# A change to a kernel

A Trainium2 kernel in raw Bass. Each change is traced through the code before it is run; then its result is given, and at the end why.

## The inputs

The reference program's inputs, by name, type and shape:

~~~text
x: float32 [8, 128, 256]
ctx_512: float32 [8, 128, 64]
g_xattn: float32 [2]
g_ffn: float32 [2]
L0_ffn_w_gate_up: float32 [1408, 256]
L0_ffn_w_down: float32 [256, 704]
L1_xattn_Wq: float32 [2048, 256]
L1_xattn_w_kc_q: float32 [16, 128, 192]
L1_xattn_w_kc_kv: float32 [16, 128, 64]
L1_xattn_W_qr: float32 [16, 192, 64]
L1_xattn_W_kr: float32 [16, 64, 64]
L1_xattn_Wo: float32 [256, 2048]
L1_ffn_w_up_q: int32 [1024, 256]
L1_ffn_w_up_scale: float32 [1024, 4]
L1_ffn_b_up: float32 [1024]
L1_ffn_w_up_lora_a: float32 [256, 16]
L1_ffn_w_up_lora_b: float32 [16, 1024]
L1_ffn_w_down_q: int32 [256, 1024]
L1_ffn_w_down_scale: float32 [256, 16]
L1_ffn_b_down: float32 [256]
L1_ffn_w_down_lora_a: float32 [1024, 16]
L1_ffn_w_down_lora_b: float32 [16, 256]
~~~

## The kernel

This version passes the check below. Parts that the changes do not touch are left out, as marked.

~~~python
from contextlib import ExitStack
import concourse.bass as bass
import numpy as np
from concourse import mybir
ACT = mybir.ActivationFunctionType
ALU = mybir.AluOpType
X = mybir.AxisListType.X
F32 = mybir.dt.float32
BF16 = mybir.dt.bfloat16
I32 = mybir.dt.int32
P = 128
NB, S, D = 8, 128, 256
DC = D // P
CTX = 64
LN_EPS = 1e-5
HD, KV, G = 8, 8, 4
KP = KV // 2
# ... lines 18 to 22 left out
FI = 704
FO = 2 * FI
OC = FO // P
IC = (FI + P - 1) // P
ILAST = FI - (IC - 1) * P
QMAX = 127.0
MAGIC = 1.5 * 2.0 ** 23
QEPS = 1e-8
H1, DCQ, R = 16, 192, 64
HP = H1 // 2
QT = 4
PT2 = HP // QT
CW = 3 * P
FH = 1024
HC = FH // P
LR = 16
BLK = 64
def stacked_ffn_attention_kernel(nc, x, ctx_kv, g_xattn, g_ffn, w1, w2, wq, kcq, kckv, wqr_t, wkr_t, wo_t,
                                 upq_t, ups_t, b_up, up_a_t, up_b, dnq_t, dns_t, b_dn, dn_a_t, dn_b,
                                 ident_in, cosq, sinq, cosk, sink, out):
    with ExitStack() as stack:
        def sb(name, shape, dt=F32):
            return stack.enter_context(nc.sbuf_tensor(name, shape, dt))
        def psum(name):
            return stack.enter_context(nc.psum_tensor(name, [P, 1024], F32))
        def sem(name):
            return stack.enter_context(nc.semaphore(name))
        PA = [psum("PA0"), psum("PA1")]
        PB = [psum("PB0"), psum("PB1")]
        PAb = [t[:, :].bitcast(BF16) for t in PA]
        PBb = [t[:, :].bitcast(BF16) for t in PB]
        ident = sb("ident", [P, P])
        ident_b = sb("ident_b", [P, P], BF16)
        onesf = sb("onesf", [P, P])
        ones_b = sb("ones_b", [P, P], BF16)
        neghalf = sb("neghalf", [P, 1])
        gx = sb("gx", [P, 2])
        gf = sb("gf", [P, 2])
        tx = sb("tx", [P, 2])
        tf = sb("tf", [P, 2])
        ck = sb("ck", [P, CTX])
        sk = sb("sk", [P, CTX])
        W1T = sb("W1T", [P, DC, FO], BF16)
        w1s_b = sb("w1s_b", [P, FO])
        W2T = sb("W2T", [P, IC, D], BF16)
        w2s_b = sb("w2s_b", [P, D])
        WC = sb("WC", [P, DC, HP * CW])
        M = sb("M", [P, 2, HP, 4, 64])
        N2 = sb("N2", [P, HP, D])
        WU = sb("WU", [P, DC, FH])
        WD = sb("WD", [P, HC, D])
        b3 = sb("b3", [P, FH + D], BF16)
# ... lines 75 to 79 left out
        area1 = take(9216)
# ... lines 81 to 87 left out
        w1_in = area1[:, 0:2816].rearrange("p (c d) -> p c d", c=OC)
        w1q = area1[:, 2816:4224].bitcast(BF16).rearrange("p (c d) -> p c d", c=OC)
        w2_in = area1[:, 4224:5632].rearrange("p (c d) -> p c d", c=2)
        w2q = area1[:, 5632:6336].bitcast(BF16).rearrange("p (c d) -> p c d", c=2)
        diag = area1[:, 6336:8000].rearrange("p (c d) -> p c d", c=OC + 2)
# ... lines 93 to 98 stand in the diff
        fold = [take(4096), take(4096)]
        late = [0]
        def share():
# ... lines 102 to 108 stand in the diff
        xT3 = rest[:, 1024:1408].rearrange("p (c s) -> p c s", s=P)
        xT4 = rest[:, 1408:1664].rearrange("p (c s) -> p c s", s=P)
        hqT = rest[:, 1664:2048].bitcast(BF16).rearrange("p (c s) -> p c s", s=P)
        xqT = rest[:, 2048:2176].bitcast(BF16).rearrange("p (c s) -> p c s", s=P)
        hq = rest[:, 2176:2528].bitcast(BF16)
        xq = rest[:, 2528:2656].bitcast(BF16)
# ... lines 115 to 120 stand in the diff
        ld_b = small[64:64 + LR, FH:FH + D]
        x0 = sb("x0", [P, D])
        xr = sb("xr", [P, D])
        ctx0 = sb("ctx0", [P, CTX])
        xh1 = sb("xh1", [P, HQ, HD])
# ... lines 126 to 145 left out
        nm1 = sb("nm1", [P, 8, H1], BF16)
        mT1 = sb("mT1", [3 * H1, P], BF16)
        rs1 = sb("rs1", [P, H1])
        w1c = sb("w1c", [P, 3, OC])
        w2c = sb("w2c", [P, 3, 2])
        st = [sb(f"st{n}", [P, 7]) for n in range(4)]
        mv = [sb(f"mv{n}", [P, 2]) for n in range(4)]
# ... lines 153 to 159 stand in the diff
        pool_setup, dve_setup, gates_ready = sem("pool_setup"), sem("dve_setup"), sem("gates_ready")
# ... lines 161 to 167 stand in the diff
        k_part, sk_ready, v_ready = many("k_part", 4), sem("sk_ready"), sem("v_ready")
        qT_full, kT_full, qst_ready, kst_ready = sem("qT_full"), sem("kT_full"), sem("qst_ready"), sem("kst_ready")
        s0_full, max0_done = many("s0_full", KP), many("max0_done", KP)
        nm0_ready, mT0_full, mT0_ready = sem("nm0_ready"), sem("mT0_full"), sem("mT0_ready")
        s0T_full, exp0_done = many("s0T_full", KP), many("exp0_done", KP)
        pv0_full, ot_ready, oT_full = sem("pv0_full"), sem("ot_ready"), sem("oT_full")
        x1_ready = sem("x1_ready")
        xq_ready = sem("xq_ready")
        xqT_full, xqT_ready, gate_full, up_full = sem("xqT_full"), sem("xqT_ready"), sem("gate_full"), sem("up_full")
        gs_ready, us_ready, th_ready = sem("gs_ready"), sem("us_ready"), sem("th_ready")
        hq_ready = sem("hq_ready")
        hqT_full, hqT_ready, dn0_full = sem("hqT_full"), sem("hqT_ready"), sem("dn0_full")
# ... lines 180 to 189 left out
        up1_full, h2T_ready, y_full, y_ready = many("up1_full", 2), many("h2T_ready", 2), sem("y_full"), sem("y_ready")
# ... lines 191 to 210 left out
        def heads_in(hg):
            a = fold[hg // 2][:, (hg % 2) * 1792:(hg % 2 + 1) * 1792]
# ... lines 213 to 219 stand in the diff
        def pairs(tile):
            return tile[:, 0:PT2 * CW].rearrange("p (a c) -> p a c", a=PT2)
# ... lines 222 to 266 stand in the diff
                for u in used:
                    wait(sp, u, value(sp, n))
                sp.dma_start(dst[:], batch(dram, n)).then_inc(s, 16)
            def maxima0(n):
                wait(sp, mT0_ready, value(sp, n + 1))
                for e in range(2):
                    sp.dma_start(Qst[64 * e + KROWS:64 * e + MROWS, :, :], mT0[48 * e:48 * e + 48, :]).then_inc(l_mrow0, 16)
# ... lines 274 to 285 stand in the diff
            def step(i, a, f, q):
                load(xr, x, i, l_xr, x1_ready)
                load(ctx1, ctx_kv, i, l_ctx1, kr_ready)
                if q:
                    load(x0, x, i + 2, l_x0, sq_ready)
                if a:
                    maxima0(i + 1)
                if q:
                    load(ctx0, ctx_kv, i + 2, l_ctx0, v_ready, sk_ready)
                maxima1(i)
            schedule_q(sp, before, step, lambda: None)
        @block.gpsimd
        def _(pool):
            nc.gpsimd.memset(ones_b[:], 1.0).then_inc(pool_setup, 1)
            nc.gpsimd.memset(onesf[:], 1.0).then_inc(pool_setup, 1)
            nc.gpsimd.memset(neghalf[:], -0.5).then_inc(pool_setup, 1)
            nc.gpsimd.memset(Sq[:, :, KROWS:64], 0.0).then_inc(pool_setup, 1)
            nc.gpsimd.memset(Sk[:, :, MROWS:64], 0.0).then_inc(pool_setup, 1)
            nc.gpsimd.memset(Sk[:, :, KROWS:MROWS], 1.0).then_inc(pool_setup, 1)
# ... lines 305 to 313 stand in the diff
            slots = Sk[:, :, 0:KROWS].rearrange("p k (a b d) -> p k a b d", a=2, b=3)
            cv = ctx0[:].rearrange("p (k d) -> p k d", d=HD)
            twice = [P, KV, 2, HD]
            one = onesf[:, 0:KV * HD].rearrange("p (k d) -> p k d", d=HD)
            one2 = onesf[:].rearrange("p (k b d) -> p k b d", b=2, d=HD)
            def keys0(n):
                t, v = value(pool, n), value(pool, n + 1)
                wait(pool, l_ctx0, value(pool, 16 * n + 16))
                wait(pool, kT_full, t)
                nc.gpsimd.tensor_tensor(slots[:, :, :, 0, :], cv.unsqueeze(2).broadcast_to(twice), one2, ALU.mult).then_inc(k_part[0], 1)
                nc.gpsimd.tensor_tensor(slots[:, :, 1, 2, :], cv, one, ALU.mult)
                wait(pool, k_part[0], v)
                nc.gpsimd.tensor_tensor(rk1[:], cv, slots[:, :, 0, 0, :], ALU.subtract).then_inc(k_part[1], 1)
                wait(pool, k_part[1], v)
                nc.gpsimd.tensor_tensor(slots[:, :, :, 1, :], rk1[:].unsqueeze(2).broadcast_to(twice), one2, ALU.mult).then_inc(k_part[2], 1)
                wait(pool, k_part[2], v)
                nc.gpsimd.tensor_tensor(rk2[:], rk1[:], slots[:, :, 0, 1, :], ALU.subtract).then_inc(k_part[3], 1)
                wait(pool, k_part[3], v)
                nc.gpsimd.tensor_tensor(slots[:, :, 0, 2, :], rk2[:], one, ALU.mult).then_inc(sk_ready, 1)
            def values0(n):
                wait(pool, pv0_full, value(pool, n))
                nc.gpsimd.tensor_tensor(Vaug[:, :, 0:HD], cv, one, ALU.mult).then_inc(v_ready, 1)
            def keys1(n):
                v = value(pool, n + 1)
                wait(pool, l_ctx1, value(pool, 16 * n + 16))
                nc.gpsimd.tensor_tensor(kt1[:], ctx1[:], ck[:], ALU.mult).then_inc(kr_part[0], 1)
                nc.gpsimd.tensor_tensor(kt2[:, 0:32], ctx1[:, 32:64], sk[:, 0:32], ALU.mult)
                nc.gpsimd.tensor_tensor(kt2[:, 32:64], ctx1[:, 0:32], sk[:, 32:64], ALU.mult).then_inc(kr_part[1], 1)
                wait(pool, kr_part[0], v)
                wait(pool, kr_part[1], v)
                wait(pool, pv1_full[1], value(pool, n))
# ... lines 345 to 355 stand in the diff
                keys1(i)
                if f:
                    power(3, u)
                power(2, v)
                if q:
                    power(0, x)
                    keys0(i + 2)
                    values0(i + 2)
# ... lines 364 to 391 stand in the diff
                nc.scalar.copy(dst[:, :, 0, :], src[:, :, 0, :])
# ... lines 393 to 400 stand in the diff
            def queries0(v):
                wait(act, qT_full, v)
                nc.scalar.copy(Qst, PAb[0][:, 0:2048].rearrange("p (b s) -> p b s", s=P)).then_inc(qst_ready, 1)
            def maxima0(v):
                wait(act, mT0_full, v)
                nc.scalar.copy(mT0[:], PAb[0][0:3 * HQ, 0:P]).then_inc(mT0_ready, 1)
            def exp0(v, kp):
                wait(act, s0T_full[kp], v)
                nc.scalar.activation(PT[:, kp, :], PA[(kp + 1) % 2][:], ACT.Exp, scale=SC0).then_inc(exp0_done[kp], 1)
# ... lines 410 to 418 left out
            def hidden0(v):
                wait(act, hqT_full, v)
                nc.scalar.copy(hqT[:, 0:IC - 1, :], PBb[0][:, 1024:1024 + (IC - 1) * P].rearrange("p (c s) -> p c s", s=P))
                nc.scalar.copy(hqT[0:ILAST, IC - 1, :], PBb[0][0:ILAST, 1024 + (IC - 1) * P:1024 + IC * P]).then_inc(hqT_ready, 1)
# ... lines 423 to 438 left out
            def ffn_tokens1(v):
                wait(act, xT4_full, v)
                nc.scalar.copy(xT4, PB[0][:, 512:512 + DC * P].rearrange("p (c s) -> p c s", s=P)).then_inc(xT4_ready, 1)
            def relu1(v, half):
                wait(act, up1_full[half], v)
                nc.scalar.activation(h2T[:, 4 * half:4 * half + 4, :],
                                     PB[1][:, 512 * half:512 * half + 512].rearrange("p (c s) -> p c s", s=P),
                                     ACT.Relu).then_inc(h2T_ready[half], 1)
            def batch(dram, n):
                return (dram[n] if isinstance(n, int) else dram[bass.ds(n, 1)].rearrange("b s d -> (b s) d"))
            def store(n):
# ... lines 450 to 463 stand in the diff
                tokens0(v)
                if f:
                    contexts1(u)
                tanh0(v)
                if a:
                    keys0(w)
                hidden0(v)
                if a:
                    queries0(w)
                if f:
                    ffn_tokens1(u)
                    relu1(u, 0)
                tokens1(v)
                if f:
                    relu1(u, 1)
                queries1(v, 0)
                queries1(v, 1)
                queries1(v, 2)
                if a:
                    maxima0(w)
                queries1(v, 3)
                if a:
                    for kp in range(KP):
                        exp0(w, kp)
                maxima1(v)
                if f:
                    store(i - 1)
# ... lines 491 to 498 left out
            schedule(act, before, step, after)
            act.wait_ge(stored, 16 * (NB + 1))
# ... lines 501 to 541 stand in the diff
                nc.vector.tensor_copy(dst[:, :, 0, :], src[:, :, 0, :])
# ... lines 543 to 566 stand in the diff
                wait(dve, dve_link, linked[0] + linked[1])
            def normalise(n, v, src, parts):
                y0, ve, a, b, y1 = rv[n][:, 1:2], rv[n][:, 0:1], rv[n][:, 2:3], rv[n][:, 3:4], rv[n][:, 4:5]
                link(nc.vector.bn_stats(st[n][:, 0:6], src))
                nc.vector.memset(st[n][:, 6:7], 0.0)
                link(nc.vector.bn_aggr(mv[n][:], st[n][:, 0:6]))
                nc.vector.tensor_scalar(ve, mv[n][:, 1:2], LN_EPS, None, ALU.add).then_inc(ln_ve[n], 1)
# ... lines 574 to 606 left out
            def maxima0(v):
                for kp in range(KP):
                    wait(dve, max0_done[kp], v)
                mx, r1, r2 = (t[:].rearrange("p (e h) -> p e h", e=2) for t in (mx0, mr1, mr2))
                minus_parts(mx, lambda c: nm0[:, :, c, :], r1, r2, nm0_ready)
# ... lines 612 to 631 left out
            def hidden0(v):
                wait(dve, gate_full, v)
                nc.vector.scalar_tensor_tensor(gs, PA[0][:, 0:FI], qx[:, 1:2], w1s_b[:, 0:FI], ALU.mult, ALU.mult).then_inc(gs_ready, 1)
                wait(dve, up_full, v)
                nc.vector.scalar_tensor_tensor(us, PA[1][:, 0:FI], qx[:, 3:4], w1s_b[:, FI:FO], ALU.mult, ALU.mult).then_inc(us_ready, 1)
                wait(dve, gs_ready, v)
                wait(dve, us_ready, v)
                link(nc.vector.tensor_tensor(gu, gs, us, ALU.mult))
                wait(dve, th_ready, v)
                link(nc.vector.scalar_tensor_tensor(hm, th, 1.0, gu, ALU.add, ALU.mult))
                scale_of(hm, qh)
                link(nc.vector.tensor_scalar(us, hm, qh[:, 2:3], MAGIC, ALU.mult, ALU.add))
                nc.vector.tensor_scalar(hq, us, MAGIC, None, ALU.subtract).then_inc(hq_ready, 1)
# ... lines 645 to 669 left out
            def contexts1(v, e):
# ... lines 671 to 673 left out
                nc.vector.tensor_tensor(cx.rearrange("p (a e) c -> p a e c", e=2)[:, :, e, :], o[:, :, 0:CTX],
                                        rs1[:, e * HP:(e + 1) * HP].unsqueeze(2).broadcast_to([P, HP, CTX]),
                                        ALU.mult).then_inc(cx_ready[e], 1)
            def residual2(v):
                wait(dve, y_ready, v)
                wait(dve, o1_full, v)
                nc.vector.scalar_tensor_tensor(x3, PB[1][:, 0:D], tx[:, 1:2], x2, ALU.mult, ALU.add).then_inc(x3_ready, 1)
# ... lines 681 to 683 left out
            def result(v):
                wait(dve, y_full, v)
                wait(dve, stored, value(dve, 16 * v))
# ... lines 687 to 696 stand in the diff
            def step(i, a, f, q):
# ... lines 698 to 700 left out
                    linked[0] = value(dve, first + (i - 1) * LINKS)
# ... lines 702 to 707 stand in the diff
                hidden0(v)
# ... lines 709 to 740 left out
            schedule_q(dve, before, step, after)
        @block.tensor
# ... lines 743 to 769 stand in the diff
                    if hg:
                        pe.wait_ge(fold_taken[c], hg)
# ... lines 772 to 779 stand in the diff
                    for a in range(4):
                        p = pg * 4 + a
                        q0 = p * CW
                        o = PB[cs][:, a * 256:(a + 1) * 256]
                        k0, k1 = wkrT[r, 2 * p * R:(2 * p + 1) * R], wkrT[r, (2 * p + 1) * R:(2 * p + 2) * R]
                        mm(o[:, 0:64], wqrT[r, q0:q0 + P], k0)
                        mm(o[0:64, 64:128], wqrT[r, q0 + P:q0 + 192], k0)
# ... lines 787 to 814 stand in the diff
                wait(pe, sk_ready, v)
                for b in range(KP):
                    ins = nc.tensor.transpose(PAb[1][:, 1024 + b * P:1024 + (b + 1) * P], Sk[:, 2 * b:2 * b + 2, :].rearrange("p h c -> p (h c)"),
                                              ident_b[:])
                ins.then_inc(kT_full, 1)
                wait(pe, sq_ready, v)
# ... lines 821 to 837 left out
            def maxima0(v):
                wait(pe, nm0_ready, v)
                nc.tensor.transpose(PAb[0][0:3 * HQ, 0:P], nm0[:].rearrange("p e c h -> p (e c h)"), ident_b[:]).then_inc(mT0_full, 1)
# ... lines 841 to 850 left out
            def values0(v):
                wait(pe, v_ready, v)
                wait(pe, exp0_done[2], v)
                wait(pe, exp0_done[3], v)
                for k in range(KV):
                    j = 32 * (k % 4)
                    ins = mm(PA[1][j:j + 32, (k // 4) * 512:(k // 4 + 1) * 512], Vaug[:, k, :], PT[:, k // 2, (k % 2) * 512:(k % 2 + 1) * 512])
                ins.then_inc(pv0_full, 1)
# ... lines 859 to 868 left out
            def gate_up0(v):
                wait(pe, xqT_ready, v)
                for half, full in ((0, gate_full), (1, up_full)):
                    for a, b in ((0, 512), (512, FI)):
# ... lines 873 to 880 stand in the diff
                ins.then_inc(hqT_full, 1)
            def down0(v):
                wait(pe, hqT_ready, v)
                for c in range(IC):
# ... lines 885 to 963 left out
            def up1(v, half):
# ... lines 965 to 971 left out
                ins.then_inc(up1_full[half], 1)
            def down1(v, half, after_scores):
# ... lines 974 to 979 left out
                for k in range(4 * half, 4 * half + 4):
                    mm(y, h2T[:, k, :], WD[:, k, :], k == 0, False)
# ... lines 982 to 999 stand in the diff
                    values1(u, 1)
# ... lines 1001 to 1004 left out
                if a:
# ... lines 1006 to 1012 stand in the diff
                if f:
# ... lines 1014 to 1065 left out
def rope_constants():
    sin, cos = rope_table(S, DCQ)
    half = DCQ // 2
# ... lines 1069 to 1075 left out
def kernel(x, ctx_512, g_xattn, g_ffn, L0_ffn_w_gate_up, L0_ffn_w_down, L1_xattn_Wq, L1_xattn_w_kc_q, L1_xattn_w_kc_kv,
# ... lines 1077 to 1083 left out
    half = DCQ // 2
    wqr_swapped = np.concatenate([wqr[:, half:], wqr[:, :half]], axis=1)
    cosq, sinq, cosk, sink = rope_constants()
# ... lines 1087 to 1106 left out
~~~

## The check

Each version is built for the chip and then run in the instruction-level simulator with its race detector on. The run must end, and the outputs must be finite and agree with the reference within bounds. A version can fail by a data race, a semaphore race, a deadlock, NaN or inf, wrong values, a read of memory that it has not written, or a refusal by the build. The simulator fills memory that was never written with NaN and refuses most reads of bytes that still belong to an earlier tile. The race detector takes semaphore waits and drains, with what follows from them, as order. Queue order serves between TensorE's matmuls and transposes, except in the row-tile case below; on another engine it does not order a compute instruction's write after an earlier compute instruction's read, whatever the distance. It also counts as data races, when nothing orders them, two engines on one PSUM bank and 32-partition quadrant, reads included; two matmuls from different row tiles of one tiling mode into one bank and quadrant; and two Pool instructions in which different Q7 cores both read or both write the same 16 partitions, the cores being counted from each operand's start partition. A wait on an engine's compute instruction covers its earlier compute instructions. Most reads of SBUF or PSUM bytes last written under another tensor's name are refused, padding included.

## Change 1, to the kernel above

~~~diff
--- before.py
+++ after.py
@@ -93,6 +93,7 @@
         area0 = take(7168)
         PT = area0[:, 0:4096].rearrange("p (k c) -> p k c", k=KP)
         OT = area0[:, 4096:5120].rearrange("p (k c) -> p k c", k=2)
+        rq1, rq2 = (area0[:, 4096 + i * D:4096 + (i + 1) * D].rearrange("p (h d) -> p h d", d=HD) for i in range(2))
         Sq = area0[:, 5120:6144].bitcast(BF16).rearrange("p (h c) -> p h c", h=HQ)
         Qst = area0[:, 6144:7168].bitcast(BF16).rearrange("p (b s) -> p b s", b=KP * G)
         gs, us, th, gu, hm = (area0[:, i * FI:(i + 1) * FI] for i in range(5))
@@ -102,7 +103,6 @@
             late[0] += D
             return fold[0][:, late[0] - D:late[0]]
         at0, x1, xh2, xqm, dn0, x2, xh3, x3, xh4, yo = (share() for _ in range(10))
-        rq1, rq2 = (share().rearrange("p (h d) -> p h d", d=HD) for _ in range(2))
         cq, sq = fold[0][:, 3072:3072 + CW], fold[0][:, 3072 + CW:3072 + 2 * CW]
         rest = fold[1]
         Mrow = rest[:, 0:1024].bitcast(BF16).rearrange("p (h s) -> p h s", h=H1)
@@ -115,6 +115,7 @@
         small = take(1920)
         b_in = small[0:3, 0:FH + D]
         bs = small[0:3, FH + D:].bitcast(BF16)
+        b_part = sb("b_part", [3, FH + D], BF16)
         lu_a = small[32:32 + LR, 0:D]
         lu_b = small[32:32 + LR, D:D + FH]
         ld_a = small[64:64 + LR, 0:FH]
@@ -153,7 +154,7 @@
         rv = [sb(f"rv{n}", [P, 5]) for n in range(4)]
         def many(name, n):
             return [sem(f"{name}{i}") for i in range(n)]
-        l_const, l_w1, l_w2, l_small = sem("l_const"), sem("l_w1"), sem("l_w2"), sem("l_small")
+        l_ident, l_const, l_w1, l_w2, l_small = sem("l_ident"), sem("l_const"), sem("l_w1"), sem("l_w2"), sem("l_small")
         l_heads, l_rope, l_out, l_up, l_dn = many("l_heads", 4), sem("l_rope"), many("l_out", 2), sem("l_up"), sem("l_dn")
         l_x0, l_xr, l_tables, l_ctx0, l_ctx1, l_mrow0, l_mrow1, stored = (sem("l_x0"), sem("l_xr"), sem("l_tables"), sem("l_ctx0"), sem("l_ctx1"), sem("l_mrow0"),
                                                           sem("l_mrow1"), sem("stored"))
@@ -161,7 +162,7 @@
         w1q_ready, w2q_ready, diag_ready = sem("w1q_ready"), sem("w2q_ready"), sem("diag_ready")
         ffn0_full, ffn0_taken = sem("ffn0_full"), sem("ffn0_taken")
         fold_full, fold_taken, fold_lora = many("fold_full", 2), many("fold_taken", 2), sem("fold_lora")
-        lora_added = sem("lora_added")
+        lora_added, bias_link = sem("lora_added"), sem("bias_link")
         ln_ve, ln_pow = many("ln_ve", 4), many("ln_pow", 4)
         dve_link = sem("dve_link")
         sq_ready = sem("sq_ready")
@@ -213,7 +214,7 @@
             return (a[:, 0:1024].rearrange("p (h d) -> p h d", h=4), a[:, 1024:1792].rearrange("p (h q) -> p h q", h=4))
         wqrT, wkrT = fold[0][:, 0:HP * CW], fold[0][:, HP * CW:HP * CW + H1 * R]
         def out_in(c):
-            a = fold[1 - c]
+            a = area1[:, 4096 + c * 2560:4096 + (c + 1) * 2560]
             return (a[:, 0:2048].rearrange("p (h d) -> p h d", h=8), a[:, 2048:2560].rearrange("p (h d) -> p h d", h=8))
         upq, ups = fold[1][:, 0:2048].bitcast(I32), fold[1][:, 2048:4096]
         dnq, dns = fold[0][:, 0:2048].bitcast(I32), fold[0][:, 2048:4096]
@@ -222,45 +223,6 @@
         block = stack.enter_context(nc.Block())
         @block.sync
         def _(sp):
-            for dst, src in ((ident, ident_in), (ck, cosk), (sk, sink)):
-                sp.dma_start(dst[:], src).then_inc(l_const, 16)
-            for dst, src in ((gx, g_xattn), (gf, g_ffn)):
-                sp.dma_start(dst[:], src.partition_broadcast(P)).then_inc(l_const, 16)
-            sp.dma_start(w1_in, w1.rearrange("(c p) d -> p c d", p=P)).then_inc(l_w1, 16)
-            sp.dma_start(w2_in, w2.rearrange("(c p) d -> p c d", p=P)).then_inc(l_w2, 16)
-            for hg in range(4):
-                a, b = heads_in(hg)
-                sp.dma_start(a, wq[hg * 512:(hg + 1) * 512, :].rearrange("(h k) d -> k h d", k=P)).then_inc(l_heads[hg], 16)
-                sp.dma_start(b, kcq[hg * 4:(hg + 1) * 4].rearrange("h k q -> k h q")).then_inc(l_heads[hg], 16)
-            for dst, src in ((lu_a, up_a_t), (lu_b, up_b), (ld_a, dn_a_t), (ld_b, dn_b)):
-                sp.dma_start(dst, src).then_inc(l_small, 16)
-            sp.dma_start(b_in[:, 0:FH], b_up.partition_broadcast(3)).then_inc(l_small, 16)
-            sp.dma_start(b_in[:, FH:FH + D], b_dn.partition_broadcast(3)).then_inc(l_small, 16)
-            sp.wait_ge(fold_full[0], 2)
-            sp.wait_ge(fold_full[1], 2)
-            sp.dma_start(wqrT, wqr_t).then_inc(l_rope, 16)
-            sp.dma_start(wkrT[0:64, :], wkr_t).then_inc(l_rope, 16)
-            sp.dma_start(wkrT[64:128, :], wkr_t).then_inc(l_rope, 16)
-            def load_out(c):
-                a, b = out_in(c)
-                sp.dma_start(a, wo_t[:, c * 8:(c + 1) * 8, :]).then_inc(l_out[c], 16)
-                sp.dma_start(b, kckv[c * 8:(c + 1) * 8].rearrange("h k q -> k h q")).then_inc(l_out[c], 16)
-            sp.wait_ge(fold_full[0], 4)
-            sp.wait_ge(fold_full[1], 4)
-            load_out(0)
-            sp.wait_ge(fold_full[0], 6)
-            sp.wait_ge(fold_full[1], 6)
-            load_out(1)
-            sp.wait_ge(fold_full[0], 7)
-            sp.dma_start(upq.rearrange("p (c h) -> p c h", c=DC), upq_t.rearrange("(c p) h -> p c h", p=P)).then_inc(l_up, 16)
-            for blk in range(D // BLK):
-                sp.dma_start(ups[(blk % 2) * BLK:(blk % 2 + 1) * BLK, (blk // 2) * FH:(blk // 2 + 1) * FH],
-                             ups_t[blk].partition_broadcast(BLK)).then_inc(l_up, 16)
-            sp.wait_ge(fold_full[1], 7)
-            sp.dma_start(dnq.rearrange("p (c d) -> p c d", c=HC), dnq_t.rearrange("(c p) d -> p c d", p=P)).then_inc(l_dn, 16)
-            for b in range(2):
-                sp.dma_start(dns[b * BLK:(b + 1) * BLK, :].rearrange("p (c d) -> p c d", c=HC),
-                             dns_t.rearrange("(c b) d -> b c d", b=2)[b].partition_broadcast(BLK)).then_inc(l_dn, 16)
             def batch(dram, n):
                 return (dram[n] if isinstance(n, int) else dram[bass.ds(n, 1)].rearrange("b s d -> (b s) d"))
             def load(dst, dram, n, s, *used):
@@ -274,12 +236,53 @@
             def maxima1(n):
                 wait(sp, mT1_ready, value(sp, n + 1))
                 sp.dma_start(Mrow[0:3, :, :], mT1[:]).then_inc(l_mrow1, 16)
+            def load_heads(hg):
+                a, b = heads_in(hg)
+                sp.dma_start(a, wq[hg * 512:(hg + 1) * 512, :].rearrange("(h k) d -> k h d", k=P)).then_inc(l_heads[hg], 16)
+                sp.dma_start(b, kcq[hg * 4:(hg + 1) * 4].rearrange("h k q -> k h q")).then_inc(l_heads[hg], 16)
+            def folded(n):
+                sp.wait_ge(fold_full[0], n)
+                sp.wait_ge(fold_full[1], n)
             def before():
                 load(x0, x, 0, l_x0)
                 load(ctx0, ctx_kv, 0, l_ctx0)
+                sp.dma_start(ident[:], ident_in).then_inc(l_ident, 16)
+                load_heads(0)
+                sp.dma_start(w1_in, w1.rearrange("(c p) d -> p c d", p=P)).then_inc(l_w1, 16)
+                load_heads(1)
+                for dst, src in ((ck, cosk), (sk, sink)):
+                    sp.dma_start(dst[:], src).then_inc(l_const, 16)
+                for dst, src in ((gx, g_xattn), (gf, g_ffn)):
+                    sp.dma_start(dst[:], src.partition_broadcast(P)).then_inc(l_const, 16)
+                load_heads(2)
                 load(x0, x, 1, l_x0, sq_ready)
+                load_heads(3)
+                sp.dma_start(w2_in, w2.rearrange("(c p) d -> p c d", p=P)).then_inc(l_w2, 16)
+                folded(2)
+                sp.dma_start(wqrT, wqr_t).then_inc(l_rope, 16)
+                sp.dma_start(wkrT[0:64, :], wkr_t).then_inc(l_rope, 16)
+                sp.dma_start(wkrT[64:128, :], wkr_t).then_inc(l_rope, 16)
+                maxima0(0)
                 load(ctx0, ctx_kv, 1, l_ctx0, v_ready, sk_ready)
-                maxima0(0)
+                for dst, src in ((lu_a, up_a_t), (lu_b, up_b), (ld_a, dn_a_t), (ld_b, dn_b)):
+                    sp.dma_start(dst, src).then_inc(l_small, 16)
+                sp.dma_start(b_in[:, 0:FH], b_up.partition_broadcast(3)).then_inc(l_small, 16)
+                sp.dma_start(b_in[:, FH:FH + D], b_dn.partition_broadcast(3)).then_inc(l_small, 16)
+                folded(4)
+                sp.dma_start(upq.rearrange("p (c h) -> p c h", c=DC), upq_t.rearrange("(c p) h -> p c h", p=P)).then_inc(l_up, 16)
+                for blk in range(D // BLK):
+                    sp.dma_start(ups[(blk % 2) * BLK:(blk % 2 + 1) * BLK, (blk // 2) * FH:(blk // 2 + 1) * FH],
+                                 ups_t[blk].partition_broadcast(BLK)).then_inc(l_up, 16)
+                folded(6)
+                sp.dma_start(dnq.rearrange("p (c d) -> p c d", c=HC), dnq_t.rearrange("(c p) d -> p c d", p=P)).then_inc(l_dn, 16)
+                for b in range(2):
+                    sp.dma_start(dns[b * BLK:(b + 1) * BLK, :].rearrange("p (c d) -> p c d", c=HC),
+                                 dns_t.rearrange("(c b) d -> b c d", b=2)[b].partition_broadcast(BLK)).then_inc(l_dn, 16)
+                sp.wait_ge(ffn0_full, 6)
+                for c in range(2):
+                    a, b = out_in(c)
+                    sp.dma_start(a, wo_t[:, c * 8:(c + 1) * 8, :]).then_inc(l_out[c], 16)
+                    sp.dma_start(b, kckv[c * 8:(c + 1) * 8].rearrange("h k q -> k h q")).then_inc(l_out[c], 16)
                 sp.wait_ge(lora_added, 4)
                 sp.dma_start(cq, cosq).then_inc(l_tables, 16)
                 sp.dma_start(sq, sinq).then_inc(l_tables, 16)
@@ -305,9 +308,6 @@
             nc.gpsimd.memset(Vaug[:, :, HD:HD + 1], 1.0).then_inc(pool_setup, 1)
             nc.gpsimd.memset(Vaug[:, :, HD + 1:32], 0.0).then_inc(pool_setup, 1)
             nc.gpsimd.memset(KR[:, 2 * CTX:2 * CTX + 1], 1.0).then_inc(pool_setup, 1)
-            nc.gpsimd.memset(b3[:], 0.0).then_inc(pool_setup, 1)
-            nc.gpsimd.memset(M[:], 0.0).then_inc(pool_setup, 1)
-            pool.wait_ge(l_const, 16 * 5)
             def power(n, v):
                 wait(pool, ln_ve[n], v)
                 nc.gpsimd.tensor_tensor(rv[n][:, 1:2], rv[n][:, 0:1], neghalf[:], ALU.pow).then_inc(ln_pow[n], 1)
@@ -345,11 +345,38 @@
                 nc.gpsimd.tensor_tensor(KR[:, 0:2 * CTX].rearrange("p (a c) -> p a c", a=2),
                                         kt1[:].unsqueeze(1).broadcast_to([P, 2, CTX]),
                                         kt2[:].unsqueeze(1).broadcast_to([P, 2, CTX]), ALU.add).then_inc(kr_ready, 1)
+            def biases():
+                n = FH + D
+                row, ones3 = b3[0:3, :], onesf[0:3, 0:1].broadcast_to([3, n])
+                def one_row(r):
+                    return ident[0:3, r:r + 1].broadcast_to([3, n])
+                steps = [0]
+                def link(ins):
+                    steps[0] += 1
+                    ins.then_inc(bias_link, 1)
+                    pool.wait_ge(bias_link, steps[0])
+                pool.wait_ge(l_small, 16 * 6)
+                link(nc.gpsimd.tensor_tensor(bs, b_in, ones3, ALU.mult))
+                link(nc.gpsimd.tensor_tensor(row, bs, one_row(0), ALU.mult))
+                for r in (1, 2):
+                    link(nc.gpsimd.tensor_tensor(b_in, b_in, bs, ALU.subtract))
+                    link(nc.gpsimd.tensor_tensor(bs, b_in, ones3, ALU.mult))
+                    link(nc.gpsimd.tensor_tensor(b_part[:], bs, one_row(r), ALU.mult))
+                    link(nc.gpsimd.tensor_tensor(row, row, b_part[:], ALU.add))
             def before():
-                for n in range(2):
-                    power(0, n + 1)
-                    keys0(n)
-                    values0(n)
+                pool.wait_ge(pool_setup, 9)
+                power(0, 1)
+                keys0(0)
+                values0(0)
+                nc.gpsimd.memset(b3[:], 0.0).then_inc(pool_setup, 1)
+                nc.gpsimd.memset(M[:], 0.0).then_inc(pool_setup, 1)
+                pool.wait_ge(l_ident, 16)
+                pool.wait_ge(l_const, 16 * 4)
+                pool.wait_ge(pool_setup, 11)
+                power(0, 2)
+                keys0(1)
+                biases()
+                values0(1)
             def step(i, a, f, q):
                 u, v, x = value(pool, i), value(pool, i + 1), value(pool, i + 3)
                 power(1, v)
@@ -364,28 +391,37 @@
             schedule_q(pool, before, step, lambda: power(3, NB))
         @block.scalar
         def _(act):
-            act.wait_ge(l_const, 16 * 5)
-            nc.scalar.activation(tx[:], gx[:], ACT.Tanh).then_inc(gates_ready, 1)
-            nc.scalar.activation(tf[:], gf[:], ACT.Tanh).then_inc(gates_ready, 1)
-            act.wait_ge(gates_ready, 2)
-            for c in range(DC):
-                act.wait_ge(ffn0_full, 1 + c)
-                nc.scalar.copy(W1T[:, c, :], PAb[c][:, 0:FO]).then_inc(ffn0_taken, 1)
-            act.wait_ge(ffn0_full, 3)
-            nc.scalar.copy(W2T[:, 0:IC - 1, :], PAb[0][:, 0:(IC - 1) * D].rearrange("p (c d) -> p c d", d=D))
-            nc.scalar.copy(W2T[0:ILAST, IC - 1, :], PAb[0][0:ILAST, (IC - 1) * D:IC * D]).then_inc(ffn0_taken, 1)
-            act.wait_ge(ffn0_full, 4)
-            nc.scalar.copy(w1s_b[:, 0:1024], PA[1][:]).then_inc(ffn0_taken, 1)
-            act.wait_ge(ffn0_full, 5)
-            nc.scalar.copy(w1s_b[:, 1024:FO], PA[0][:, 0:FO - 1024]).then_inc(ffn0_taken, 1)
-            act.wait_ge(ffn0_full, 6)
-            nc.scalar.activation(w2s_b[:], PA[1][:, 0:D], ACT.Copy, scale=tf[:, 0:1]).then_inc(ffn0_taken, 1)
-            for hg in range(4):
-                act.wait_ge(fold_full[0], hg + 1)
-                nc.scalar.copy(WC[:, 0, hg * 768:(hg + 1) * 768].rearrange("p (h q) -> p h q", h=4),
-                               PB[0][:].rearrange("p (h q) -> p h q", h=4)[:, :, 0:DCQ]).then_inc(fold_taken[0], 1)
-            act.wait_ge(pool_setup, 11)
-            for pg in range(2):
+            def gates():
+                act.wait_ge(l_const, 16 * 4)
+                nc.scalar.activation(tx[:], gx[:], ACT.Tanh).then_inc(gates_ready, 1)
+                nc.scalar.activation(tf[:], gf[:], ACT.Tanh).then_inc(gates_ready, 1)
+                act.wait_ge(gates_ready, 2)
+            def fold_heads(hg):
+                for c in range(DC):
+                    act.wait_ge(fold_full[c], hg + 1)
+                    nc.scalar.copy(WC[:, c, hg * 768:(hg + 1) * 768].rearrange("p (h q) -> p h q", h=4),
+                                   PB[c][:].rearrange("p (h q) -> p h q", h=4)[:, :, 0:DCQ]).then_inc(fold_taken[c], 1)
+            def scales0():
+                act.wait_ge(w1q_ready, 1)
+                act.wait_ge(w2q_ready, 1)
+                for k in range(OC + 2):
+                    sc = w1c[:, 1, k:k + 1] if k < OC else w2c[:, 1, k - OC:k - OC + 1]
+                    nc.scalar.activation(diag[:, k, :], ident[:], ACT.Copy, scale=sc).then_inc(diag_ready, 1)
+            def weights0():
+                for c in range(DC):
+                    act.wait_ge(ffn0_full, 1 + c)
+                    nc.scalar.copy(W1T[:, c, :], PAb[c][:, 0:FO]).then_inc(ffn0_taken, 1)
+                act.wait_ge(ffn0_full, 3)
+                nc.scalar.copy(W2T[:, 0:IC - 1, :], PAb[0][:, 0:(IC - 1) * D].rearrange("p (c d) -> p c d", d=D))
+                nc.scalar.copy(W2T[0:ILAST, IC - 1, :], PAb[0][0:ILAST, (IC - 1) * D:IC * D]).then_inc(ffn0_taken, 1)
+                act.wait_ge(ffn0_full, 4)
+                nc.scalar.copy(w1s_b[:, 0:1024], PA[1][:]).then_inc(ffn0_taken, 1)
+                act.wait_ge(ffn0_full, 5)
+                nc.scalar.copy(w1s_b[:, 1024:FO], PA[0][:, 0:FO - 1024]).then_inc(ffn0_taken, 1)
+                act.wait_ge(ffn0_full, 6)
+                nc.scalar.activation(w2s_b[:], PA[1][:, 0:D], ACT.Copy, scale=tf[:, 0:1]).then_inc(ffn0_taken, 1)
+            def fold_rope(pg):
+                act.wait_ge(pool_setup, 11)
                 act.wait_ge(fold_full[0], 5 + pg)
                 src = PB[0][:].rearrange("p (a k c) -> p a k c", a=4, k=4)
                 dst = M[:, 0, pg * 4:(pg + 1) * 4, :, :]
@@ -393,8 +429,9 @@
                 nc.scalar.copy(dst[:, :, 3, :], src[:, :, 3, :])
                 nc.scalar.copy(dst[0:64, :, 1, :], src[0:64, :, 1, :])
                 nc.scalar.copy(dst[64:128, :, 2, :], src[64:128, :, 2, :]).then_inc(fold_taken[0], 1)
-            act.wait_ge(fold_full[0], 7)
-            nc.scalar.copy(N2[:, 0:4, :], PB[0][:].rearrange("p (a d) -> p a d", a=4)).then_inc(fold_taken[0], 1)
+            def fold_out():
+                act.wait_ge(fold_full[0], 7)
+                nc.scalar.copy(N2[:, 0:4, :], PB[0][:].rearrange("p (a d) -> p a d", a=4)).then_inc(fold_taken[0], 1)
             def keys0(v):
                 wait(act, kT_full, v)
                 nc.scalar.copy(Kst[:], PAb[1][:, 1024:1024 + KP * P].rearrange("p (b s) -> p b s", s=P)).then_inc(kst_ready, 1)
@@ -450,14 +487,26 @@
                 wait(act, y_ready, value(act, n + 2))
                 act.dma_start(batch(out, n), yo).then_inc(stored, 16)
             def before():
+                fold_heads(0)
                 keys0(1)
                 queries0(1)
+                fold_heads(1)
+                fold_heads(2)
                 maxima0(1)
+                fold_heads(3)
                 for kp in range(KP):
                     exp0(1, kp)
+                gates()
+                fold_rope(0)
+                scales0()
+                weights0()
+                fold_rope(1)
+                act.wait_ge(sq_ready, 2)
             def step(i, a, f):
                 u, v, w = value(act, i), value(act, i + 1), value(act, i + 2)
                 outputs0(v)
+                if not f:
+                    fold_out()
                 if f:
                     exp1(u, 0)
                     exp1(u, 1)
@@ -501,41 +550,21 @@
         @block.vector
         def _(dve):
             setup = [0]
-            def step(ins):
+            def step_of_setup(ins):
                 setup[0] += 1
                 ins.then_inc(dve_setup, 1)
                 dve.wait_ge(dve_setup, setup[0])
+            def row_scales(w_in, c):
+                step_of_setup(nc.vector.tensor_reduce(c[:, 0, :], w_in, X, ALU.max, apply_absolute_value=True))
+                step_of_setup(nc.vector.tensor_scalar(c[:, 1, :], c[:, 0, :], 1.0 / QMAX, QEPS, ALU.mult, ALU.max))
+                step_of_setup(nc.vector.reciprocal(c[:, 2, :], c[:, 1, :]))
             def quantise(w_in, wq_out, c, n, ready):
-                step(nc.vector.tensor_reduce(c[:, 0, :], w_in, X, ALU.max, apply_absolute_value=True))
-                step(nc.vector.tensor_scalar(c[:, 1, :], c[:, 0, :], 1.0 / QMAX, QEPS, ALU.mult, ALU.max))
-                step(nc.vector.reciprocal(c[:, 2, :], c[:, 1, :]))
                 for k in range(n):
                     ins = nc.vector.tensor_scalar(w_in[:, k, :], w_in[:, k, :], c[:, 2, k:k + 1], MAGIC, ALU.mult, ALU.add)
-                step(ins)
+                step_of_setup(ins)
                 nc.vector.tensor_scalar(wq_out, w_in, MAGIC, None, ALU.subtract).then_inc(ready, 1)
-            dve.wait_ge(l_const, 16 * 5)
-            step(nc.vector.tensor_copy(ident_b[:], ident[:]))
-            dve.wait_ge(l_w1, 16)
-            quantise(w1_in, w1q, w1c, OC, w1q_ready)
-            dve.wait_ge(l_w2, 16)
-            quantise(w2_in, w2q, w2c, 2, w2q_ready)
-            for k in range(OC + 2):
-                sc = w1c[:, 1, k:k + 1] if k < OC else w2c[:, 1, k - OC:k - OC + 1]
-                nc.vector.tensor_scalar(diag[:, k, :], ident[:], sc, None, ALU.mult).then_inc(diag_ready, 1)
-            for hg in range(4):
-                dve.wait_ge(fold_full[1], hg + 1)
-                nc.vector.tensor_copy(WC[:, 1, hg * 768:(hg + 1) * 768].rearrange("p (h q) -> p h q", h=4),
-                                      PB[1][:].rearrange("p (h q) -> p h q", h=4)[:, :, 0:DCQ]).then_inc(fold_taken[1], 1)
-            dve.wait_ge(pool_setup, 11)
-            dve.wait_ge(l_small, 16 * 6)
-            row = b3[0:3, :]
-            step(nc.vector.tensor_copy(bs, b_in))
-            step(nc.vector.tensor_scalar(row, bs, ident[0:3, 0:1], None, ALU.mult))
-            for r in (1, 2):
-                step(nc.vector.tensor_tensor(b_in, b_in, bs, ALU.subtract))
-                step(nc.vector.tensor_copy(bs, b_in))
-                step(nc.vector.scalar_tensor_tensor(row, bs, ident[0:3, r:r + 1], row, ALU.mult, ALU.add))
-            for pg in range(2):
+            def fold_rope(pg):
+                dve.wait_ge(pool_setup, 11)
                 dve.wait_ge(fold_full[1], 5 + pg)
                 src = PB[1][:].rearrange("p (a k c) -> p a k c", a=4, k=4)
                 dst = M[:, 1, pg * 4:(pg + 1) * 4, :, :]
@@ -543,24 +572,28 @@
                 nc.vector.tensor_copy(dst[:, :, 3, :], src[:, :, 3, :])
                 nc.vector.tensor_copy(dst[0:64, :, 1, :], src[0:64, :, 1, :])
                 nc.vector.tensor_copy(dst[64:128, :, 2, :], src[64:128, :, 2, :]).then_inc(fold_taken[1], 1)
-            dve.wait_ge(fold_full[1], 7)
-            nc.vector.tensor_copy(N2[:, 4:8, :], PB[1][:].rearrange("p (a d) -> p a d", a=4)).then_inc(fold_taken[1], 1)
-            dve.wait_ge(l_up, 16 * 5)
-            step(nc.vector.scalar_tensor_tensor(WU[:].rearrange("p c h -> p (c h)"), upq, -7.5, ups, ALU.add, ALU.mult))
-            for c in range(DC):
-                dve.wait_ge(fold_lora, 1 + c)
-                nc.vector.tensor_tensor(WU[:, c, :], WU[:, c, :], PB[c][:], ALU.add).then_inc(lora_added, 1)
-            dve.wait_ge(l_dn, 16 * 3)
-            step(nc.vector.scalar_tensor_tensor(WD[:].rearrange("p c d -> p (c d)"), dnq, -7.5, dns, ALU.add, ALU.mult))
-            for c in range(2):
-                dve.wait_ge(fold_lora, 3 + c)
-                half = WD[:, 4 * c:4 * c + 4, :].rearrange("p c d -> p (c d)")
-                nc.vector.tensor_tensor(half, half, PB[c][:], ALU.add).then_inc(lora_added, 1)
-            step(nc.vector.memset(Mrow, 0.0))
-            nc.vector.memset(yo[:, 0:1], 0.0).then_inc(stored, 16)
-            nc.vector.memset(yo[:, 1:2], 0.0).then_inc(y_ready, 1)
-            step(nc.vector.memset(nm1[:, 3:8, :], 0.0))
-            dve.wait_ge(gates_ready, 2)
+            def fold_out():
+                dve.wait_ge(fold_full[1], 7)
+                nc.vector.tensor_copy(N2[:, 4:8, :], PB[1][:].rearrange("p (a d) -> p a d", a=4)).then_inc(fold_taken[1], 1)
+            def fold_up():
+                dve.wait_ge(l_up, 16 * 5)
+                step_of_setup(nc.vector.scalar_tensor_tensor(WU[:].rearrange("p c h -> p (c h)"), upq, -7.5, ups, ALU.add, ALU.mult))
+                for c in range(DC):
+                    dve.wait_ge(fold_lora, 1 + c)
+                    nc.vector.tensor_tensor(WU[:, c, :], WU[:, c, :], PB[c][:], ALU.add).then_inc(lora_added, 1)
+            def fold_down():
+                dve.wait_ge(l_dn, 16 * 3)
+                step_of_setup(nc.vector.scalar_tensor_tensor(WD[:].rearrange("p c d -> p (c d)"), dnq, -7.5, dns, ALU.add, ALU.mult))
+                for c in range(2):
+                    dve.wait_ge(fold_lora, 3 + c)
+                    half = WD[:, 4 * c:4 * c + 4, :].rearrange("p c d -> p (c d)")
+                    nc.vector.tensor_tensor(half, half, PB[c][:], ALU.add).then_inc(lora_added, 1)
+            def clear():
+                step_of_setup(nc.vector.memset(Mrow, 0.0))
+                step_of_setup(nc.vector.memset(nm1[:, 3:8, :], 0.0))
+                nc.vector.memset(yo[:, 0:1], 0.0).then_inc(stored, 16)
+                nc.vector.memset(yo[:, 1:2], 0.0).then_inc(y_ready, 1)
+                dve.wait_ge(gates_ready, 2)
             def link(ins):
                 linked[1] += 1
                 ins.then_inc(dve_link, 1)
@@ -687,10 +720,23 @@
                 nc.vector.scalar_tensor_tensor(yo, PB[1][:, 512:512 + D], tf[:, 1:2], x3, ALU.mult, ALU.add).then_inc(y_ready, 1)
             def before():
                 queries0(1)
+                dve.wait_ge(l_ident, 16)
+                step_of_setup(nc.vector.tensor_copy(ident_b[:], ident[:]))
+                dve.wait_ge(l_w1, 16)
+                row_scales(w1_in, w1c)
                 for kp in range(KP):
                     maximum0(1, kp)
                 maxima0(1)
+                quantise(w1_in, w1q, w1c, OC, w1q_ready)
+                dve.wait_ge(l_w2, 16)
+                row_scales(w2_in, w2c)
+                quantise(w2_in, w2q, w2c, 2, w2q_ready)
+                fold_rope(0)
                 queries0(2)
+                fold_rope(1)
+                fold_up()
+                fold_down()
+                clear()
                 dve.wait_ge(l_tables, 32)
                 linked[0], linked[1] = linked[1], 0
             LINKS = 49
@@ -702,6 +748,8 @@
                 u, v, w, x = value(dve, i), value(dve, i + 1), value(dve, i + 2), value(dve, i + 3)
                 residual0(v)
                 tokens0(v)
+                if not f:
+                    fold_out()
                 if f:
                     contexts1(u, 0)
                     contexts1(u, 1)
@@ -743,27 +791,7 @@
         def _(pe):
             def mm(out_, lhsT, rhs, start=True, stop=True):
                 return nc.tensor.matmul(out_, lhsT, rhs, start=start, stop=stop, skip_group_check=True)
-            pe.wait_ge(w1q_ready, 1)
-            for c in range(DC):
-                for k in range(OC):
-                    ins = nc.tensor.transpose(PAb[c][:, k * P:(k + 1) * P], w1q[:, k, c * P:(c + 1) * P], ident_b[:])
-                ins.then_inc(ffn0_full, 1)
-            pe.wait_ge(w2q_ready, 1)
-            pe.wait_ge(ffn0_taken, 1)
-            for c in range(IC):
-                w = P if c < IC - 1 else ILAST
-                for oc in range(2):
-                    ins = nc.tensor.transpose(PAb[0][0:w, c * D + oc * P:c * D + (oc + 1) * P],
-                                              w2q[:, oc, c * P:c * P + w], ident_b[:])
-            ins.then_inc(ffn0_full, 1)
-            pe.wait_ge(pool_setup, 11)
-            pe.wait_ge(diag_ready, OC + 2)
-            for n, (k0, k1) in enumerate(((0, 8), (8, OC), (OC, OC + 2))):
-                pe.wait_ge(ffn0_taken, 2 + n)
-                for k in range(k0, k1):
-                    ins = mm(PA[(n + 1) % 2][:, (k - k0) * P:(k - k0 + 1) * P], onesf[:], diag[:, k, :])
-                ins.then_inc(ffn0_full, 1)
-            for hg in range(4):
+            def fold_heads(hg):
                 pe.wait_ge(l_heads[hg], 32)
                 a, b = heads_in(hg)
                 for c in range(DC):
@@ -772,8 +800,30 @@
                     for h in range(4):
                         ins = mm(PB[c][:, h * 256:h * 256 + DCQ], a[:, h, c * P:(c + 1) * P], b[:, h, :])
                     ins.then_inc(fold_full[c], 1)
-            pe.wait_ge(l_rope, 48)
-            for pg in range(2):
+            def weights0_up():
+                pe.wait_ge(w1q_ready, 1)
+                for c in range(DC):
+                    pe.wait_ge(exp0_done[3 - c], 1)
+                    for k in range(OC):
+                        ins = nc.tensor.transpose(PAb[c][:, k * P:(k + 1) * P], w1q[:, k, c * P:(c + 1) * P], ident_b[:])
+                    ins.then_inc(ffn0_full, 1)
+            def weights0_down():
+                pe.wait_ge(w2q_ready, 1)
+                pe.wait_ge(ffn0_taken, 1)
+                for c in range(IC):
+                    w = P if c < IC - 1 else ILAST
+                    for oc in range(2):
+                        ins = nc.tensor.transpose(PAb[0][0:w, c * D + oc * P:c * D + (oc + 1) * P],
+                                                  w2q[:, oc, c * P:c * P + w], ident_b[:])
+                ins.then_inc(ffn0_full, 1)
+                pe.wait_ge(diag_ready, OC + 2)
+                for n, (k0, k1) in enumerate(((0, 8), (8, OC), (OC, OC + 2))):
+                    pe.wait_ge(ffn0_taken, 2 + n)
+                    for k in range(k0, k1):
+                        ins = mm(PA[(n + 1) % 2][:, (k - k0) * P:(k - k0 + 1) * P], onesf[:], diag[:, k, :])
+                    ins.then_inc(ffn0_full, 1)
+            def fold_rope(pg):
+                pe.wait_ge(l_rope, 48)
                 for cs in range(2):
                     pe.wait_ge(fold_taken[cs], 4 + pg)
                     r = slice(64 * cs, 64 * cs + 64)
@@ -787,28 +837,26 @@
                         mm(o[64:128, 128:192], wqrT[r, q0 + 192:q0 + 256], k1)
                         ins = mm(o[:, 192:256], wqrT[r, q0 + 256:q0 + CW], k1)
                     ins.then_inc(fold_full[cs], 1)
-            for c in range(2):
+            def fold_out(c):
                 pe.wait_ge(l_out[c], 32)
-                pe.wait_ge(fold_taken[c], 6)
                 a, b = out_in(c)
                 for h in range(8):
                     e = 64 * (h % 2)
                     ins = mm(PB[c][e:e + 64, (h // 2) * D:(h // 2 + 1) * D], b[:, h, :], a[:, h, :])
                 ins.then_inc(fold_full[c], 1)
-            pe.wait_ge(l_small, 16 * 6)
-            for c in range(DC):
-                pe.wait_ge(fold_taken[c], 7)
-                for h in range(2):
-                    ins = mm(PB[c][:, h * 512:(h + 1) * 512], lu_a[:, c * P:(c + 1) * P], lu_b[:, h * 512:(h + 1) * 512])
-                ins.then_inc(fold_lora, 1)
-            for c in range(2):
-                pe.wait_ge(lora_added, 1 + c)
-                for h in range(4):
-                    k = c * 4 + h
-                    ins = mm(PB[c][:, h * D:(h + 1) * D], ld_a[:, k * P:(k + 1) * P], ld_b[:])
-                ins.then_inc(fold_lora, 1)
-            pe.wait_ge(lora_added, 4)
-            pe.wait_ge(ffn0_taken, 6)
+            def fold_ffn():
+                pe.wait_ge(l_small, 16 * 6)
+                for c in range(DC):
+                    pe.wait_ge(fold_taken[c], 6)
+                    for h in range(2):
+                        ins = mm(PB[c][:, h * 512:(h + 1) * 512], lu_a[:, c * P:(c + 1) * P], lu_b[:, h * 512:(h + 1) * 512])
+                    ins.then_inc(fold_lora, 1)
+                for c in range(2):
+                    pe.wait_ge(lora_added, 1 + c)
+                    for h in range(4):
+                        k = c * 4 + h
+                        ins = mm(PB[c][:, h * D:(h + 1) * D], ld_a[:, k * P:(k + 1) * P], ld_b[:])
+                    ins.then_inc(fold_lora, 1)
             def stacks0(v):
                 t = value(pe, v - 1)
                 wait(pe, us_ready, t)
@@ -873,8 +921,10 @@
                         for c in range(DC):
                             ins = mm(PA[half][:, a:b], xqT[:, c, :], W1T[:, c, half * FI + a:half * FI + b], c == 0, c == DC - 1)
                     ins.then_inc(full, 1)
-            def hidden0(v):
+            def hidden0(v, f):
                 wait(pe, hq_ready, v)
+                if not f:
+                    pe.wait_ge(fold_taken[0], 7)
                 for c in range(IC):
                     w = P if c < IC - 1 else ILAST
                     ins = nc.tensor.transpose(PBb[0][0:w, 1024 + c * P:1024 + (c + 1) * P], hq[:, c * P:c * P + w], ident_b[:])
@@ -982,18 +1032,37 @@
                 if half == 1:
                     mm(y, ones_b[:], b3[:, FH:FH + D], False, True).then_inc(y_full, 1)
             def before():
+                pe.wait_ge(pool_setup, 9)
+                fold_heads(0)
+                pe.wait_ge(l_ident, 16)
+                pe.wait_ge(dve_setup, 1)
                 stacks0(1)
+                fold_heads(1)
                 for kp in range(KP):
                     scores0(1, kp)
+                fold_heads(2)
                 maxima0(1)
+                fold_heads(3)
                 for kp in range(KP):
                     scores0T(1, kp)
+                fold_rope(0)
+                weights0_up()
+                fold_rope(1)
+                weights0_down()
+                fold_ffn()
+                pe.wait_ge(ffn0_taken, 6)
+                pe.wait_ge(lora_added, 4)
+                pe.wait_ge(bias_link, 10)
             def step(i, a, f):
                 u, v, w = value(pe, i), value(pe, i + 1), value(pe, i + 2)
                 values0(v)
+                if not f:
+                    fold_out(0)
                 if f:
                     scores1T(u, 0)
                 outputs0(v)
+                if not f:
+                    fold_out(1)
                 if f:
                     scores1T(u, 1)
                     values1(u, 0)
@@ -1006,7 +1075,7 @@
                     stacks0(w)
                 if f:
                     outputs1(u)
-                hidden0(v)
+                hidden0(v, f)
                 down0(v)
                 if a:
                     scores0(w, 0)
~~~

### Trace

1. The hunks in order.
- rq1, rq2 move from `share()` in fold[0] to area0[4096:4608], inside OT.
- b_part is added, [3, 1280] bf16.
- l_ident and bias_link are added.
- `out_in` moves from fold to area1[4096:9216].
- SP setup loads are rebuilt inside `before()`.
- Pool: the b3 and M memsets move, `biases()` is added, and waits are on pool_setup 9 and 11.
- ACT: takes both halves of fold_heads, makes diag, and interleaves setup with batch 0.
- DVE: setup becomes functions, and the bias work leaves it.
- PE: the same split; `fold_out` runs in step 0 under `not f`; `hidden0` gains f.

2. Pool counts. The memsets before the first wait are ones_b, onesf, neghalf, Sq, Sk, Sk, Vaug, Vaug, KR: nine, so `pool_setup, 9` holds. b3 and M make 11. The l_const DMAs are now ck, sk, gx, gf: four, matching `16 * 4`. PE first reads onesf in weights0_down, after `pe.wait_ge(pool_setup, 9)`.

3. Biases on Pool. Links: 2, then 2 × 4, giving 10, which is PE's `bias_link, 10`. Operands are SBUF only, start at partition 0 and span three partitions, so one Q7 core does all the work. The Trainium skill (GPSIMD Engine Reference) warns that consecutive Pool instructions are not a barrier; every step here waits on its own increment. The b3 memset precedes `row` through pool_setup 11. ident is covered by l_ident 16. Values: row = bs × e0; then residual parts times e1 and e2 are added. Each partition gets one nonzero part, so the bf16 sum is exact. b_part is written before each read. Widths: b_in takes columns 0:1280 and bs 640 fp32 words to 1920, which is exact.

4. SP against deadlock. SP issues x0(0), ctx0(0), ident, heads 0, w1, heads 1, consts, heads 2, then waits for sq_ready 1. DVE `queries0(1)` needs only x0 and Pool's power(0, 1), so this opens. `folded(2)` needs PE fold_heads(1), after stacks0(1), which needs sk_ready, sq_ready and ident_b (`dve_setup, 1`). DVE makes ident_b right after queries0(1). `maxima0(0)` waits for mT0_ready 1; DVE reaches maxima0(1) after l_w1, already issued; PE and ACT pass fold_heads(2) on heads 2, also issued. ctx0(1) waits for v_ready and sk_ready of batch 0. Then come l_small, folded(4), l_up, folded(6), l_dn. No wait points forward.

5. Does Pool's `values0(1)` block the PE? It waits for pv0_full 1, which PE gives in step 0, after `bias_link, 10`. `biases()` stands before `values0(1)`, so no cycle forms. power(0, 2) also precedes it, and DVE queries0(2) can go.

6. ACT and PE interleave. PE fold_heads(1) needs fold_taken 1: ACT did fold_heads(0) first. PE scores0 needs kst and qst, which ACT makes before fold_heads(1). PE fold_heads(2) needs taken 2, and ACT fold_heads(1) waits only on fold_full 2. PE maxima0, then fold_heads(3), match ACT's maxima0, fold_heads(3), exp0. PE fold_rope(0) needs taken 4. ACT then does gates, fold_rope(0), scales0. DVE finishes both quantise calls before its fold_rope(0), so PE weights0_up, which precedes fold_rope(1), can run.

7. fold_taken[1] now has two incrementers: ACT for 1 to 4, DVE for 5 to 7. Could they cross? DVE's first comes after `fold_full[1], 5`, which PE gives only after `fold_taken[cs], 4`. The increments are ordered.

8. PSUM PA. exp0 kp reads PA[(kp + 1) % 2]: kp 3 reads PA[0], kp 2 reads PA[1]. weights0_up waits `exp0_done[3 - c]`: c = 0 gives 3, c = 1 gives 2, both right. The down part writes PA[0] after taken 1; diag sums go PA[1], PA[0], PA[1] after taken 2, 3, 4. values0 then writes PA[1] after `ffn0_taken, 6`. No bank is met early.

9. PSUM PB. rope waits for taken 4 and 5, the LoRA products for 6, the later ones for lora_added 1 and 2, and fold_out follows lora_added 4. In step 0 fold_out(0) and fold_out(1) stand where scores1T(u, 0) and (u, 1) stand in later steps. hidden0 waits for `fold_taken[0], 7` before PB[0]. What protects PB[1]? hidden0 also waits for hq_ready, and DVE produces that after its fold_out, so the wait covers it. The banks of outputs0 and of the PE tokens step are left out, so that span is not closed by a printed line.

10. Buffers reused by DMA. wqrT and wkrT fill fold[0] 0:4096 after both fold_full reach 2; heads 0 and 1 live there. upq and ups fill fold[1] after 4. dnq and dns fill fold[0] after 6, when rope has read it. out_in covers area1 4096:9216, over the w1q tail, w2_in, w2q and diag. `sp.wait_ge(ffn0_full, 6)` follows the last diag read, and DVE's reads and ACT's diag writes precede that through w2q_ready and diag_ready. The bound 4096 + 5120 = 9216 is exact. Other views of area1 (lines 81 to 87) are left out.

11. diag on ACT: does it read ident unordered? `w1q_ready` comes from DVE after its `l_ident` wait, so the order is transitive. The input is SBUF and the scale a [P, 1] operand, a form the Trainium skill (ScalarE: Activation LUTs) allows. ACT reads tf after gates_ready 2.

12. rq1, rq2 inside OT. In `before()` queries0(2) writes and reads rq, and ACT's outputs0(1) comes after it. `act.wait_ge(sq_ready, 2)` orders the two if outputs0 writes OT on ACT. In steady steps DVE runs queries0 two batches ahead; its place, the OT write and the OT reads lie in lines 709 to 740, 410 to 418 and 859 to 868. PE stacks0(w) waits only for sq_ready of the nearer batch, so a path such as ACT's maxima1(v), which depends on later DVE work, must carry the order. Residual0 probably orders the earlier PE read of OT. This stays open, without a visible contradiction.

13. DVE tail. WU is computed after l_up, 80 = 5 DMAs (1 + 4). WD follows l_dn, 48. `clear()` zeroes Mrow in fold[1] after fold_up and writes yo in fold[0] after fold_down. The cq and sq loads follow lora_added 4, hence the dnq and dns reads. w1s_b reaches DVE through gate_full, behind ffn0_taken 6. N2 is needed only from the next step, after the fold_taken and hq_ready waits.

14. Space: b_part adds 2,560 bytes per partition. The whole total cannot be formed because lines 126 to 145 are left out. Two more semaphores are added, against the 256 on the core, of which some are reserved.

15. Weighing. No printed line yields a certain fault. The riskiest new access is the rq scratch inside OT: `act.wait_ge(sq_ready, 2)` closes it for the first batch, and the steady loop rests on unseen order. Next is the PB use in step 0, closed by `fold_taken[0], 7` and hq_ready. The forecast is a pass, with a data race as the main alternative.

Verdict before the run: it passes the check (chance of passing: 73 in 100).

### Result

The version passed the check.

## Why change 1 passed

A near version failed with a data race:

~~~text
RaceCondition: Single-core race (core 0)
READ(neghalf) without proper synchronization with prior op WRITE(neghalf) which is Pool instruction #7, but this READ is only synchronized with Pool instructions through #4.
Prior Instruction I-180 :  PL Memset out=[dt.float32@neghalf_set:[[1, 128], [1, 1]]] mode=Const constant=3204448256  update:S[pool_setup]++1
Current Instruction I-188 :  PL TensorTensor wait:S[ln_ve0]>=1 out=[dt.float32@rv0_set+1:[[5, 128], [1, 1]]] in=[dt.float32@rv0_set:[[5, 128], [1, 1]], dt.float32@neghalf_set:[[1, 128], [1, 1]]] op=AluOpType.pow  update:S[ln_pow0]++1
~~~

From that version to this one:

~~~diff
--- before.py
+++ after.py
@@ -365,4 +365,5 @@
                     link(nc.gpsimd.tensor_tensor(row, row, b_part[:], ALU.add))
             def before():
+                pool.wait_ge(pool_setup, 9)
                 power(0, 1)
                 keys0(0)
@@ -372,4 +373,5 @@
                 pool.wait_ge(l_ident, 16)
                 pool.wait_ge(l_const, 16 * 4)
+                pool.wait_ge(pool_setup, 11)
                 power(0, 2)
                 keys0(1)
~~~

The easiest place to break was Pool's own start-up. The change drops `pool.wait_ge(l_const, 16 * 5)` and moves the first rsqrt step ahead of the remaining memsets. `power` reads `neghalf`, which a Pool memset writes, and waits only on `ln_ve[n]`. The line that keeps it right is `pool.wait_ge(pool_setup, 9)` at the head of Pool's `before()`: nine memsets stand before it, so the count is met only when all nine are done.

The near version lacks that line and the later `pool.wait_ge(pool_setup, 11)`. Its message names the pair: the `neghalf` memset (I-180) and the `pow` TensorTensor (I-188), which waits only for `S[ln_ve0]>=1`. The read is synchronized with Pool only through #4, while the write is #7. The rule comes from the message and the check: issue order on Pool is no order between a write and a later read. The 11 wait likewise puts the `b3` memset before `biases()` writes `row`; no run shows that one missing alone.

In the kernel before the change, Pool had no wait on pool_setup either. Likely the order came through other engines: ACT, DVE and PE each waited for `pool_setup, 11` in their setup, before the batch work that raises `ln_ve`.

On a chip. No chip run of this version is shown, and a pass in the simulator leaves that open.

The trace in hindsight. The forecast was right. Step 2 decided it by count: nine memsets, then b3 and M, 11. It did not name `power`'s read of `neghalf`, one access the wait protects, and step 15 ranked other places as riskiest. Step 3 closed the b3 case with pool_setup 11.

Step 6 holds: the only wait inside ACT's `fold_heads(1)` is `act.wait_ge(fold_full[c], hg + 1)`, for 2. ACT runs `keys0(1)` and `queries0(1)` before it, as the step also says, and no cycle follows.

Step 12 rested on left-out lines, with "probably orders", as did the ends of steps 9 and 10. The pass settles these doubts for the checker only.

To carry over. When setup is reordered so that an engine starts work earlier, check each constant that the engine itself writes by memset: a wait or an explicit drain must cover it before that engine's first read, as Pool's queue order does not.
